# A change to a kernel

A Trainium2 kernel in raw Bass. Each change is traced through the code before it is run; then its result is given, and at the end why.

## The inputs

From the reference program:

~~~python
kernel_name = 'mk_decoder_preln_d2_seqx_r8_1dfb91'
~~~

The reference program's inputs, by name, type and shape:

~~~text
x: float32 [8, 128, 128]
ctx_1024: float32 [8, 128, 128]
mask_Bx1xSxS2_ik1: int32 [8, 1, 128, 128]
L0_attn_W_in: float32 [128, 128]
L0_attn_W_val: float32 [128, 128]
L0_attn_W_q: float32 [128, 128]
L0_attn_W_mix: float32 [4, 128]
L0_attn_W_rout: float32 [128, 128]
L0_attn_W_up: float32 [128, 128]
L0_attn_W_gate: float32 [128, 128]
L0_attn_W_down: float32 [128, 128]
L0_attn_logit_decay: float32 [4, 32]
L0_attn_initial_state: float32 [4, 32]
L0_xattn_Wq: float32 [128, 128]
L0_xattn_bq: float32 [128]
L0_xattn_Wk: float32 [128, 128]
L0_xattn_bk: float32 [128]
L0_xattn_Wv: float32 [128, 128]
L0_xattn_bv: float32 [128]
L0_xattn_Wo: float32 [128, 128]
L0_xattn_bo: float32 [128]
L0_ffn_router_w: float32 [16, 128]
L0_ffn_bias: float32 [16]
L0_ffn_gate_w: float32 [16, 128, 128]
L0_ffn_up_w: float32 [16, 128, 128]
L0_ffn_down_w: float32 [16, 128, 128]
L0_ffn_sh_gate_w: float32 [128, 256]
L0_ffn_sh_up_w: float32 [128, 256]
L0_ffn_sh_down_w: float32 [256, 128]
L1_attn_lt_w_in: float32 [384, 128]
L1_attn_lt_b_in: float32 [384]
L1_attn_lt_w_out: float32 [128, 128]
L1_attn_lt_b_out: float32 [128]
L1_attn_st_w_in: float32 [384, 128]
L1_attn_st_b_in: float32 [384]
L1_attn_st_w_out: float32 [128, 128]
L1_attn_st_b_out: float32 [128]
L1_attn_protos: float32 [8, 128]
L1_attn_fus_w: float32 [128, 256]
L1_attn_fus_b: float32 [128]
L1_ffn_centroids: float32 [8, 128]
L1_ffn_W1: float32 [8, 128, 512]
L1_ffn_b1: float32 [8, 512]
L1_ffn_W2: float32 [8, 512, 128]
L1_ffn_b2: float32 [8, 128]
~~~

## The kernel

This version passes the check below. Parts that the changes do not touch are left out, as marked.

~~~python
from contextlib import ExitStack
import concourse.bass as bass
from concourse import mybir
F32 = mybir.dt.float32
F16 = mybir.dt.float16
BF16 = mybir.dt.bfloat16
I32 = mybir.dt.int32
ALU = mybir.AluOpType
ACT = mybir.ActivationFunctionType
X = mybir.AxisListType.X
B, S, D = 8, 128, 128
H, HD = 16, 8
G, J = 4, 4
# ... lines 14 to 23 left out
HALF = 4
# ... lines 25 to 30 left out
        self.kind, self.i, self.n, self.norm = kind, i, n, norm
def one(ap):
    return ap.rearrange("p a n -> p (a n)")
def program(nc, A, out):
    ctx = ExitStack()
    with ctx:
        def sb(name, shape, dt=F32):
            return ctx.enter_context(nc.sbuf_tensor(name, shape, dt))
# ... lines 39 to 43 left out
        xn = sb("xn", [128, B, D])
# ... lines 45 to 50 left out
        rstd = sb("rstd", [128, B])
# ... lines 52 to 80 left out
        mask_in = sb("mask_in", [128, 2, 2, S], I32)
# ... lines 82 to 88 left out
        v_pad = sb("v_pad", [128, 2, G, 160])
        ones_pad = sb("ones_pad", [128, 160])
        qkT = sb("qkT", [128, 2, 8, S], F16)
        qmT = sb("qmT", [128, 2, G, S], F16)
        smax = sb("smax", [128, 2, H])
        probs = sb("probs", [128, 2, 2, 1024])
# ... lines 95 to 101 left out
        lone = sb("lone", [128, 2, 2])
        lone_x = sb("lone_x", [128, 2, D])
        seg_m = sb("seg_m", [128, 2, 4])
        seg_c = sb("seg_c", [128, 2, SEGS])
        onehot = sb("onehot", [128, 2, SEGS], F16)
        seg_cnt = sb("seg_cnt", [128, 2, SEGS])
        seg_code = sb("seg_code", [128, 2, 2 * BITS, SEGS])
        seg_bits = sb("seg_bits", [128, 2, 2 * BITS])
# ... lines 110 to 116 stand in the diff
        grp = sb("grp", [128, B, 4])
        cmp_a = sb("cmp_a", [128, B * 4, 4])
        cmp_b = sb("cmp_b", [128, B * 4, 4])
        g_rank = sb("g_rank", [128, B, 4])
        g_sel = sb("g_sel", [128, B, 4])
# ... lines 122 to 145 left out
        hid, hid_hi, hid_lo = (a[:, :, :, :].rearrange("p s h (c t) -> p s (h c) t", c=2) for a in (probs, p_hi, p_lo))
        sc = [pb("sc0", 1024), pb("sc1", 1024)]
        bk4, bk5, bk6, bk7 = (pb(f"bk{n}", 512) for n in (4, 5, 6, 7))
# ... lines 149 to 153 left out
        AV, SUMS = bk6[:, 0:128], bk6[:, 128:256]
        own = lambda a: a.rearrange("p (i c) -> p i c", c=40)[:, :, 0:HD]
        ld_x, ld_wa, ld_wb, ld_const = (sem(n) for n in ("ld_x", "ld_wa", "ld_wb", "ld_const"))
        ld_ctx_t, ld_ctx, ld_mask = ([sem(f"{n}_{k}") for k in "ab"] for n in ("ld_ctx_t", "ld_ctx", "ld_mask"))
# ... lines 158 to 162 left out
        ln_stats, ln_step, xn_done, xnT_ps, xnT_sb, x_done, x_end = (
            sem(n) for n in ("ln_stats", "ln_step", "xn_done", "xnT_ps", "xnT_sb", "x_done", "x_end"))
        (a_mix_ps, a_mix, a_mixT, a_sub, a_exp, a_proj, a_sig, a_silu, a_upd, a_scan, a_upg, a_qs, a_rs, a_read,
         a_out) = (
            sem("a_" + n) for n in ("mix_ps", "mix", "mixT", "sub", "exp", "proj", "sig", "silu", "upd", "scan",
                                    "upg", "qs", "rs", "read", "out"))
        qk_ps, v_ps, rope_m, rope_rd, qkv_sb, v_sb = (
            sem(n) for n in ("qk_ps", "v_ps", "rope_m", "rope_rd", "qkv_sb", "v_sb"))
        u_hi, u_lo, u_stack_ps, u_qkT, u_s, u_max, u_mhi, u_m, u_qm_ps, u_qmT = (
            sem("u_" + n) for n in ("hi", "lo", "stack_ps", "qkT", "s", "max", "mhi", "m", "qm_ps", "qmT"))
        u_st, u_exp, u_vpad, u_av, u_rsum, u_norm = (
            sem("u_" + n) for n in ("st", "exp", "vpad", "av", "rsum", "norm"))
        o_ps, given_ps = (sem(n) for n in ("o_ps", "given_ps"))
        (d_seg_ps, d_onehot, d_bits_m, d_bits, d_cnt_ps, d_long, d_short_ps, d_lx, d_short, d_shT_ps,
         d_shT, e_mask, e_q, e_any) = (
            sem(n) for n in ("d_seg_ps", "d_onehot", "d_bits_m", "d_bits", "d_cnt_ps", "d_long",
                             "d_short_ps", "d_lx", "d_short", "d_shT_ps", "d_shT", "e_mask", "e_q", "e_any"))
# ... lines 180 to 186 left out
        XN_B, XN_C, XN_D, XN_F = 8, 16, 24, 40
        XT_B, XT_C, XT_D, XT_F = 2, 6, 8, 12
        LN_B, LN_C, LN_D, LN_F = 2, 6, 8, 16
# ... lines 190 to 193 left out
        KIND = {"cross": 0, "long": 0, "segment": 1, "given": 2}
        OUT_B = 4
        OUT_D = 6
        def cross(i):
            return Pair("cross", i, 2 * i, i)
        def long(j):
            return Pair("long", j, UNITS_D + 4 * j, j)
        def segment(j):
            return Pair("segment", j, UNITS_D + 2 + 4 * j, None)
# ... lines 203 to 209 stand in the diff
            return max((m for m in range(n) if place(m)[1] == place(n)[1]), default=None)
        def stacks_of(p):
            return (q_seg, k_seg, SPLIT_ROWS + BITS) if p.kind == "segment" else (q_stack, k_stack, SPLIT_ROWS)
        def parts(p, s):
            if p.kind == "given":
                return xn[:, slot_of(p) + s, :], ctx_tok[:, p.i % 2, s, :], ctx_tok[:, p.i % 2, s, :]
            return qkv[:, s, 0:D], qkv[:, s, D:2 * D], qkv[:, s, 2 * D:]
        def attention_b(stage):
            n = B // 2
            for t in range(n + 2):
                stage(cross(t) if t < n else None, cross(t - 1) if 0 <= t - 1 < n else None,
                      cross(t - 2) if t >= 2 else None, nxt=cross(t + 1) if t + 1 < n else None,
                      ahead=LN_C if t == n else None, last=LN_C if t == n + 1 else None)
        def attention_de(stage):
            n = B // 2
            order = [pair(j) for j in range(n) for pair in (long, segment)] + [given(j) for j in range(n)]
            count = len(order)
            at = lambda t: order[t] if 0 <= t < count else None
            for t in range(count + 2):
                r, p, q, done = at(t), at(t - 1), at(t - 2), at(t - 3)
                nxt = at(t + 1)
                stage(r, p, q, nxt=nxt if nxt and nxt.kind != "segment" else None,
                      late=done if done and done.kind == "segment" else None,
                      ahead=LN_F if t == count else None, last=LN_F if t == count + 1 else None)
        B_QK, B_V, B_O = 0, 512, 640
        B_LT, B_ST, B_STO, B_FUS = 768, 1152, 1536, 1664
# ... lines 236 to 239 left out
        def _(sp):
            sp.dma_start(x_all[:, :, :], A["x"].rearrange("b s d -> s b d")).then_inc(ld_x, 16)
            sp.dma_start(ident[:, :], A["ident"]).then_inc(ld_const, 16)
            sp.dma_start(wa[:, :], A["wa"]).then_inc(ld_wa, 16)
            sp.dma_start(decay_in[:, :], A["decay"]).then_inc(ld_wa, 16)
            sp.dma_start(bias_in[:, :], A["bias"].partition_broadcast(2)).then_inc(ld_const, 16)
            sp.dma_start(small[:, :], A["small"]).then_inc(ld_const, 16)
            sp.dma_start(wb[:, :], A["wb"]).then_inc(ld_wb, 16)
            sp.dma_start(rope[:, :], A["rope"]).then_inc(ld_wb, 16)
            sp.dma_start(wd[:, :], A["wd"]).then_inc(ld_wb, 16)
            sp.dma_start(lt_bo[:, :], A["lt_bo"]).then_inc(ld_wb, 16)
            sp.dma_start(r_w[:, :], A["r_w"]).then_inc(ld_wb, 16)
            sp.dma_start(r_bias[:, :], A["r_bias"].partition_broadcast(128)).then_inc(ld_wb, 16)
            sp.dma_start(b2_sb[:, :], A["b2"]).then_inc(ld_wb, 16)
            for e in range(DEPTH):
                sp.dma_start(w0[:, e, :], A["w0"][e]).then_inc(ld_w0[e], 16)
            for i in range(B // 2):
                if i >= 2:
                    sp.wait_ge(v_ps, 2 * i - 2)
                sp.dma_start(ctxT[:, i % 2, :, :], A["ctx_t"][i]).then_inc(ld_ctx_t[i % 2], 16)
            with sp.Fori(1, E0ALL // DEPTH) as p:
                for slot in range(DEPTH):
                    sp.wait_ge(c_whi, DEPTH * (p - 1) + slot + 1)
                    sp.wait_ge(c_wlo, DEPTH * (p - 1) + slot + 1)
                    sp.dma_start(w0[:, slot, :], A["w0"][bass.ds(DEPTH * p + slot, 1)].rearrange("a d n -> (a d) n"))\
                      .then_inc(ld_w0[slot], 16)
            def load_pair(i):
                sp.dma_start(ctx_tok[:, i % 2, :, :], A["ctx"][i]).then_inc(ld_ctx[i % 2], 16)
                sp.dma_start(mask_in[:, i % 2, :, :], A["mask"][i]).then_inc(ld_mask[i % 2], 16)
            load_pair(0)
            load_pair(1)
            for e in range(2):
                sp.dma_start(w1[:, e, :], A["w1"][e]).then_inc(ld_w1[e], 16)
            for i in range(2, B // 2):
                sp.wait_ge(u_vpad, given(i - 2).n + 2)
                sp.wait_ge(e_any, 3 * (i - 2) + 1)
                load_pair(i)
            with sp.Fori(1, E1 // 2) as p:
                for slot in range(2):
                    sp.wait_ge(f_wlo, 2 * p - 1 + slot)
                    sp.wait_ge(f_gelu, 16 * p + 8 * slot - 8)
                    sp.dma_start(w1[:, slot, :], A["w1"][bass.ds(2 * p + slot, 1)].rearrange("a d n -> (a d) n"))\
                      .then_inc(ld_w1[slot], 16)
            sp.wait_ge(f_acc, 2 * E1)
            sp.dma_start(out.rearrange("b s d -> s b d"), x_all[:, :, :]).then_inc(stored, 16)
            sp.wait_ge(stored, 16)
        @block.gpsimd
        def _(pool):
            def rsqrt(group, count, at=0):
                var = ln_var[:, 0:count]
                pool.wait_ge(ln_stats, 2 * group + 2)
                pool.sem_inc(wait_held_p, 1)
                pool.tensor_scalar(var, mv[:, at:at + count, 1], EPS, None, ALU.add).then_inc(ln_step, 1)
                pool.wait_ge(ln_step, LN_STEPS * group + 1)
                pool.tensor_tensor(rstd[:, at:at + count], var, minus_half[:, 0:count], ALU.pow).then_inc(ln_step, 1)
                pool.wait_ge(ln_step, LN_STEPS * group + 2)
# ... lines 296 to 298 left out
            rsqrt(0, 4)
            rsqrt(1, 4, at=4)
# ... lines 301 to 303 left out
            pool.memset(v_pad[:, :, :, :], 0.0)
            pool.memset(ones_pad[:, :], 0.0).then_inc(ready, 1)
# ... lines 306 to 310 left out
            pool.memset(own(ones_pad[:, :]), 1.0)
# ... lines 312 to 324 left out
            def copy_values(p, s):
                n = p.n + s
                _, _, v = parts(p, s)
                if p.kind == "cross":
                    pool.wait_ge(v_sb, n + 1)
                elif p.kind == "given":
# ... lines 331 to 333 left out
                if n >= 2:
                    pool.wait_ge(u_av, n - 1)
                pool.sem_inc(wait_held_p, 1)
                pool.tensor_copy(v_pad[:, s, :, :].rearrange("p g (i c) -> p g i c", c=40)[:, :, :, 0:HD],
                                 v.rearrange("p (g i c) -> p g i c", g=G, c=HD)).then_inc(u_vpad, 1)
            def split_low(r, s):
                q_all, k_all, _ = stacks_of(r)
                qq, kk, _ = parts(r, s)
                qs = q_all[:, s, :].rearrange("p (h c) -> p h c", c=SLOT)
                ks = k_all[:, s, :].rearrange("p (h c) -> p h c", c=SLOT)
# ... lines 344 to 354 stand in the diff
                    rsqrt(ahead, 4, at=4)
# ... lines 356 to 368 stand in the diff
            attention_b(stage)
            def gated_low(n, k):
                pool.wait_ge(c_ghi, n + 1)
                pool.tensor_tensor(gated_lo[:, k % DEPTH, :], gated[:, k % DEPTH, :], gated_hi[:, k % DEPTH, :],
                                   ALU.subtract).then_inc(c_glo, 1)
            rsqrt(LN_C + 1, 4)
# ... lines 375 to 387 left out
            rsqrt(LN_D, 2)
            attention_de(stage)
            rsqrt(LN_F + 1, 4)
# ... lines 391 to 396 left out
        def _(act):
            def evac_xT(dst, src, count):
                act.wait_ge(xnT_ps, count)
                act.activation(dst, src, ACT.Copy).then_inc(xnT_sb, 1)
            def evac_parts(ffn, h):
                t, bank = slice(h * 512, (h + 1) * 512), (bk5, bk4)[h][:, :]
# ... lines 403 to 405 left out
            evac_xT(xnT_all[:, 512:1024], bk5[:, :], 2)
# ... lines 407 to 413 left out
            for k, (dst, banks) in enumerate(((cand, (bank_c, bank_d)), (local_gate, (bk4[:, :], bk5[:, :])))):
                for h in range(2):
                    act.wait_ge(a_proj, 3 + 2 * k + h)
                    act.activation(dst[:, h * 512:(h + 1) * 512], banks[h], ACT.Silu).then_inc(a_silu, 1)
# ... lines 418 to 434 left out
            def exp(n, half):
                act.wait_ge(u_st, 2 * n + 2 - half)
                act.activation(probs[:, n % 2, half, :], sc[half][:, :], ACT.Exp, scale=HD ** -0.5).then_inc(u_exp, 1)
            def values_in(r, s):
                if r.n >= 2:
                    act.wait_ge(u_vpad, r.n - 1 + s)
                act.wait_ge(v_ps, r.n + s + 1)
                act.activation(qkv[:, s, 2 * D:], bk6[:, 384:512], ACT.Copy).then_inc(v_sb, 1)
            def inputs(r, s):
                act.wait_ge(u_vpad, r.n - 1 + s)
                act.wait_ge(qk_ps, r.n + s + 1)
                act.activation(qkv[:, s, :], bk5[:, 0:384], ACT.Copy).then_inc(qkv_sb, 1)
            def stacks(n, s):
                act.wait_ge(u_stack_ps, n + 1)
                act.activation(qkT[:, s, :, :].rearrange("p a b -> p (a b)"), bk7h, ACT.Copy).then_inc(u_qkT, 1)
            def stacks_m(n, s):
                act.wait_ge(u_qm_ps, n + 1)
# ... lines 452 to 462 stand in the diff
                if late:
                    act.wait_ge(d_shT_ps, late.i + 1)
                    act.activation(shortT[:, :, :].rearrange("p s t -> p (s t)"), bk4[:, 0:256], ACT.Copy)\
                       .then_inc(d_shT, 1)
                if p:
                    stacks(p.n + 1, 1)
                if r and r.kind in ("long", "segment"):
                    inputs(r, 0)
                if p:
                    stacks_m(p.n, 0)
                    exp(p.n, 1)
                    exp(p.n, 0)
                if r:
                    if r.kind == "cross":
                        values_in(r, 1)
                    stacks(r.n, 0)
                    if r.kind in ("long", "segment"):
                        inputs(r, 1)
                if q and q.kind == "segment":
# ... lines 482 to 494 left out
            act.activation(sg[:, :, :], sg[:, :, :], ACT.Exp, scale=-1.0).then_inc(r_exp, 1)
# ... lines 496 to 553 left out
        def _(pe):
            def transposes(dst, first, count, at=0):
                for k in range(count):
                    pe.wait_ge(xn_done, first + k + 1)
                    mm = pe.transpose(dst[:, k * 128:(k + 1) * 128], xn[:, at + k, :], ident[:, :])
                mm.then_inc(xnT_ps, 1)
# ... lines 560 to 593 left out
            for h in range(2):
# ... lines 595 to 597 left out
                for b in range(HALF):
                    t = slice(h * 512 + b * 128, h * 512 + b * 128 + 128)
                    dst = (bk4, bk5)[h][:, b * 128:(b + 1) * 128]
# ... lines 601 to 617 left out
            def mask_pass(dst, mask, swap):
# ... lines 619 to 621 left out
                else:
                    pe.matmul(wide, ident_b[:, :], mask.unsqueeze(1).to_broadcast([128, G, S]), start=True, stop=True)
            def heads(p, s, half, rows, stationary, moving, swap):
                mask = p.kind == "given"
                if mask:
                    for jj in range(2):
                        mask_pass(sc[half][:, jj * 512:(jj + 1) * 512], mask_b[:, p.i % 2, s, :], swap)
                for g in range(G):
                    for jj in range(2):
                        r = slice(32 * (2 * half + jj), 32 * (2 * half + jj) + rows)
                        mm = pe.matmul(sc[half][:, jj * 512 + g * 128:jj * 512 + (g + 1) * 128],
                                       stationary(r, g), moving(r, g), start=not mask, stop=True,
                                       skip_group_check=mask)
                return mm
            def scores(p, s, half):
                n = p.n + s
                rows = SPLIT_ROWS + BITS if p.kind == "segment" else SPLIT_ROWS
                pe.wait_ge(u_qkT, n + 1)
                if p.kind == "given":
                    pe.wait_ge(e_mask, p.i + 1)
                if half == 0 and n >= 2:
                    pe.wait_ge(u_exp, 2 * n - 2)
                if half == 1 and n >= 1:
                    pe.wait_ge(u_exp, 2 * n - 1)
                heads(p, s, half, rows, lambda r, g: qkT[r, s, g, :], lambda r, g: qkT[r, s, 4 + g, :],
                      False).then_inc(u_s, 1)
            def scores_T(q, s, half, more):
                n = q.n + s
                pe.wait_ge(u_qmT, n + 1)
                if half == 0 and more:
                    pe.wait_ge(u_max, 2 * n + 3)
                heads(q, s, half, SLOT, lambda r, g: qkT[r, s, 4 + g, :], lambda r, g: qmT[r, s, g, :],
                      True).then_inc(u_st, 1)
            def stack_maxima(p, s, following):
                n, q_all = p.n + s, stacks_of(p)[0]
                pe.wait_ge(u_m, n + 1)
                if following:
                    pe.wait_ge(u_qkT, n + 2)
                for g in range(G):
# ... lines 661 to 696 stand in the diff
                    pe.wait_ge(xnT_sb, XT_B + r.i + 1)
                    if s == 1:
                        pe.wait_ge(rope_rd, r.n + 1)
                    context = ctxT[:, r.i % 2, s, :]
                    add_bias(bk5[:, :], B_QK, 512)
                    out_q = bk5[:, :].rearrange("p (a b c) -> p a b c", a=2, b=2)
                    for k, lhs in enumerate((xnT[:, s * S:(s + 1) * S], context)):
                        mm = pe.matmul(out_q[:, :, k, :], lhs,
                                       wb[:, 2 * k * D:2 * (k + 1) * D].rearrange("p (a c) -> p a c", a=2),
                                       start=False, stop=True, skip_group_check=True)
                    mm.then_inc(qk_ps, 1)
                    if s == 1:
                        pe.wait_ge(v_sb, r.n + 1)
                    if q:
                        pe.wait_ge(u_norm, q.n + 1 + s)
                    add_bias(bk6[:, 384:512], B_V, 128)
                    pe.matmul(bk6[:, 384:512], context, wb[:, 4 * D:5 * D], start=False, stop=True,
                              skip_group_check=True).then_inc(v_ps, 1)
                elif r.kind in ("long", "segment"):
                    at, bias = (0, B_LT) if r.kind == "long" else (3, B_ST)
                    pe.wait_ge(xnT_sb, XT_D + r.i + 1)
                    if s == 1 or r.kind == "segment":
                        pe.wait_ge(qkv_sb, r.n + s - UNITS_D)
                    add_bias(bk5[:, 0:384], bias, 384)
                    pe.matmul(bk5[:, 0:384], xnT[:, s * S:(s + 1) * S], wd[:, at * D:(at + 3) * D],
                              start=False, stop=True, skip_group_check=True).then_inc(qk_ps, 1)
                    if s == 1 and r.kind == "long":
                        if r.i >= 1:
                            pe.wait_ge(d_lx, 9 * r.i - 3)
                        if r.i >= 2:
                            pe.wait_ge(x_done, OUT_D + r.i - 1)
                        for k in range(2):
                            mm = pe.matmul(bk4[:, 384 + 8 * k:392 + 8 * k], xnT[:, k * S:(k + 1) * S], wd[:, 10 * D:],
                                           start=True, stop=True)
                        mm.then_inc(d_seg_ps, 1)
            def segments(r):
                pe.wait_ge(d_onehot, r.i + 1)
                for s in range(2):
                    mm = pe.matmul(bk4[:, 400 + 8 * s:408 + 8 * s], ones_f[:, :], onehot[:, s, :],
                                   start=True, stop=True)
                mm.then_inc(d_cnt_ps, 1)
            def outputs(q):
                pe.wait_ge(u_norm, q.n + 2)
                if q.kind == "given":
                    pe.wait_ge(x_done, OUT_D + B // 2)
# ... lines 742 to 746 left out
                if q.kind == "cross":
                    pe.wait_ge(x_done, 2 + q.i)
                    for s in range(2):
                        dst = bk4[:, 256 + 128 * s:384 + 128 * s]
                        add_bias(dst, B_O, 128)
                        mm = pe.matmul(dst, aoT[:, 0, s, :], wb[:, 5 * D:], start=False, stop=True,
                                       skip_group_check=True)
                    mm.then_inc(o_ps, 1)
            def late_projections(late, r):
                pe.wait_ge(u_norm, late.n + 2)
                pe.wait_ge(x_done, OUT_D + late.i)
                if r.kind == "segment":
                    pe.wait_ge(d_lx, 9 * r.i + 6)
                pe.matmul(bk4[:, 0:256], wd[:, 6 * D:7 * D], aoT[:, 0, :, :].rearrange("p s t -> p (s t)"),
                          start=True, stop=True)
                for s in range(2):
                    dst = bk4[:, 256 + 128 * s:384 + 128 * s]
                    add_bias(dst, B_STO, 128)
                    mm = pe.matmul(dst, aoT[:, 1, s, :], wd[:, 7 * D:8 * D], start=False, stop=True,
                                   skip_group_check=True)
                mm.then_inc(d_short_ps, 1)
            def late_transposes(late):
                pe.wait_ge(d_short, late.i + 1)
                pe.wait_ge(d_long, late.i + 1)
# ... lines 771 to 773 left out
            def late_fusion(late):
                pe.wait_ge(d_shT, late.i + 1)
                for s in range(2):
                    dst = bk4[:, 256 + 128 * s:384 + 128 * s]
                    add_bias(dst, B_FUS, 128)
                    pe.matmul(dst, longT[:, s, :], wd[:, 8 * D:9 * D], start=False, stop=False,
                              skip_group_check=True)
                    mm = pe.matmul(dst, shortT[:, s, :], wd[:, 9 * D:10 * D], start=False, stop=True,
                                   skip_group_check=True)
                mm.then_inc(o_ps, 1)
# ... lines 784 to 811 stand in the diff
                    scores(p, 1, 0)
# ... lines 813 to 831 stand in the diff
            pe.wait_ge(made, 4)
            pe.wait_ge(ld_wb, 7 * 16)
            attention_b(stage)
            def logits(ffn, h, weights, width):
                pe.wait_ge(xnT_sb, XT_OF[ffn] + h + 1)
                for b in range(HALF * h, HALF * (h + 1)):
# ... lines 838 to 841 left out
            def gate_up(e, n, k):
# ... lines 843 to 848 left out
                t = slice(h * 512, (h + 1) * 512)
                for bank, c in ((GATE[k % DEPTH], slice(0, 128)), (UP[k % DEPTH], slice(128, 256))):
# ... lines 851 to 854 left out
            def down(n, k):
# ... lines 856 to 860 left out
                for b in range(HALF):
                    t = slice(b * 128, (b + 1) * 128)
                    dst, g_hi, g_lo = (bk4, bk5)[k % 2][:, t], gated_hi[:, k % DEPTH, t], gated_lo[:, k % DEPTH, t]
                    pe.matmul(dst, g_hi, w0_hi[:, slot, 256:384], start=True, stop=False)
                    pe.matmul(dst, g_hi, w0_lo[:, slot, 256:384], start=False, stop=False)
                    mm = pe.matmul(dst, g_lo, w0_hi[:, slot, 256:384], start=False, stop=True)
                mm.then_inc(c_y, 1)
            pe.wait_ge(u_norm, UNITS_D)
# ... lines 869 to 902 left out
            def mixed(n, k, first):
# ... lines 904 to 908 left out
                for b in range(HALF):
                    t = slice(b * 128, (b + 1) * 128)
                    dst = (bk4, bk5)[h][:, t]
                    for fc in range(FC1):
                        c = slice(512 + fc * 128, 512 + (fc + 1) * 128)
                        pe.matmul(dst, hid_hi[:, h, fc, t], w1_hi[:, slot, c], start=b == 0 and fc == 0, stop=False,
                                  skip_group_check=True)
                        pe.matmul(dst, hid_hi[:, h, fc, t], w1_lo[:, slot, c], start=False, stop=False,
                                  skip_group_check=True)
# ... lines 918 to 926 left out
            pe.wait_ge(u_norm, UNITS_D + 24)
# ... lines 928 to 960 left out
        def _(dve):
            def norm_stats(first, count, group, at=0, early=0):
                dve.sem_inc(wait_held, 1)
                for k in range(early, count):
                    op = dve.bn_stats(stats[:, at + k, :], seq(first + k))
                op.then_inc(ln_stats, 1)
                dve.wait_ge(ln_stats, 2 * group + 1)
                dve.sem_inc(wait_held, 1)
                for k in range(count):
                    op = dve.bn_aggr(mv[:, at + k, :], stats[:, at + k, :])
                op.then_inc(ln_stats, 1)
# ... lines 972 to 975 left out
            def norm_apply(first, count, group, at=0, scale=rstd):
                dve.wait_ge(ln_step, LN_STEPS * group + LN_STEPS)
                for k in range(count):
                    dve.tensor_scalar(xn[:, at + k, :], seq(first + k), mv[:, at + k, 0:1],
                                      scale[:, at + k:at + k + 1], ALU.subtract, ALU.mult).then_inc(xn_done, 1)
# ... lines 981 to 1000 left out
            dve.tensor_scalar(bias_lo[:, :], bias_lo[:, :], ident[0:2, 1:2], None, ALU.mult).then_inc(made, 1)
# ... lines 1002 to 1015 left out
            for h in range(2):
                t = slice(h * 512, (h + 1) * 512)
                dve.wait_ge(a_silu, h + 1)
                dve.tensor_tensor(cand[:, t], cand[:, t], wg[:, t], ALU.mult).then_inc(a_upd, 1)
            for h in range(2):
# ... lines 1021 to 1028 left out
                dve.tensor_tensor(wg[:, t], (bank_a, bank_b)[h], states[:, t], ALU.mult).then_inc(a_qs, 1)
                dve.wait_ge(a_proj, 9 + h)
                dve.wait_ge(a_silu, 3 + h)
                dve.tensor_tensor(local_gate[:, t], (bank_c, bank_d)[h], local_gate[:, t], ALU.mult).then_inc(a_upg, 1)
                dve.wait_ge(a_mixT, 1)
                dve.wait_ge(a_rs, h + 1)
                dve.tensor_tensor(states[:, t], (bk6, bk7)[h][:, :], wg[:, t], ALU.mult).then_inc(a_read, 1)
            for h in range(2):
                xs = x_all[:, HALF * h:HALF * (h + 1), :].rearrange("p b d -> p (b d)")
                dve.wait_ge(a_out, h + 1)
                dve.tensor_tensor(xs, (bk4, bk5)[h][:, :], xs, ALU.add).then_inc(x_done, 1)
                if h == 0:
                    dve.wait_ge(x_done, 1)
                    norm_stats(0, 2, LN_B)
            dve.wait_ge(x_done, 2)
# ... lines 1044 to 1052 left out
            def maxima(p, s, half):
                n, (q_all, _, top) = p.n + s, stacks_of(p)
                dve.wait_ge(u_s, 2 * n + half + 1)
                dve.tensor_reduce(smax[:, s, 8 * half:8 * half + 8],
                                  sc[half][:, :].rearrange("p (h k) -> p h k", k=S), X, ALU.max).then_inc(u_max, 1)
# ... lines 1058 to 1062 left out
                dve.tensor_scalar(slots[:, :, :, top], m, -1.0 / MAX_SCALE, None, ALU.mult).then_inc(u_mhi, 1)
                dve.wait_ge(u_mhi, n + 1)
                dve.scalar_tensor_tensor(slots[:, :, :, top + 1], m, -1.0 / MAX_SCALE, slots[:, :, :, top],
                                         ALU.mult, ALU.subtract).then_inc(u_m, 1)
            def normalise(q, s):
                n = q.n + s
                dve.wait_ge(u_av, n + 1)
                dve.reciprocal(inv_sum[:, s, :], SUMS).then_inc(u_rsum, 1)
# ... lines 1071 to 1075 left out
                dve.tensor_tensor(aoT[:, KIND[q.kind], s, :], AV, inv_sum[:, s, :], ALU.mult).then_inc(u_norm, 1)
            def rotate(p, s):
# ... lines 1078 to 1082 left out
                dve.tensor_tensor(rope_s[:, s, :], bk5[:, 256:512], rope[:, 256:512], ALU.mult).then_inc(rope_rd, 1)
                dve.wait_ge(rope_rd, n + 1)
                dve.tensor_tensor(qkv[:, s, 0:2 * D], rope_c[:, s, :], rope_s[:, s, :], ALU.add).then_inc(rope_m, 1)
            def inputs_segment(p):
# ... lines 1087 to 1091 left out
                dve.tensor_reduce(seg_m[:, :, 0], logits, X, ALU.max).then_inc(d_lx, 1)
                dve.wait_ge(d_lx, 9 * i + 1)
                dve.tensor_tensor(seg_c[:, :, :], logits, each(seg_m[:, :, 0]), ALU.is_equal).then_inc(d_lx, 1)
                dve.wait_ge(d_lx, 9 * i + 2)
                dve.tensor_tensor(seg_c[:, :, :], seg_c[:, :, :], falling, ALU.mult).then_inc(d_lx, 1)
                dve.wait_ge(d_lx, 9 * i + 3)
                dve.tensor_reduce(seg_m[:, :, 1], seg_c[:, :, :], X, ALU.max).then_inc(d_lx, 1)
                dve.wait_ge(d_lx, 9 * i + 4)
# ... lines 1100 to 1103 left out
                for s in range(2):
                    op = dve.tensor_tensor(seg_code[:, s, :, :], code,
                                           onehot[:, s:s + 1, :].to_broadcast([128, 2 * BITS, SEGS]), ALU.mult)
                op.then_inc(d_lx, 1)
                dve.wait_ge(d_lx, 9 * i + 5)
# ... lines 1109 to 1118 left out
            def counts(p):
# ... lines 1120 to 1122 left out
                dve.tensor_tensor(seg_cnt[:, :, :], in_each, onehot[:, :, :], ALU.mult).then_inc(d_lx, 1)
                dve.wait_ge(d_lx, 9 * i + 6)
                dve.tensor_reduce(seg_m[:, :, 2], seg_cnt[:, :, :], X, ALU.add).then_inc(d_lx, 1)
            def alone(p):
                i = p.i
                dve.wait_ge(d_lx, 9 * i + 7)
                dve.tensor_scalar(lone[:, :, 0], seg_m[:, :, 2], 1.0, None, ALU.is_equal)
# ... lines 1130 to 1136 stand in the diff
                dve.wait_ge(ld_mask[i % 2], 16 * (i // 2) + 16)
                if i:
                    dve.wait_ge(e_mask, i)
                dve.tensor_scalar(masked[:, :, :], mask_in[:, i % 2, :, :], 0, None, ALU.is_equal).then_inc(e_any, 1)
                dve.wait_ge(e_any, 3 * i + 1)
                dve.tensor_reduce(mask_any[:, :, 0], masked[:, :, :], X, ALU.min).then_inc(e_any, 1)
                dve.wait_ge(e_any, 3 * i + 2)
                dve.tensor_scalar(mask_any[:, :, 1], mask_any[:, :, 0], 0.0, None, ALU.is_equal).then_inc(e_any, 1)
            def inputs_given(p):
                i = p.i
                dve.wait_ge(e_any, 3 * i + 3)
                for s in range(2):
                    op = dve.tensor_scalar(mask_b[:, i % 2, s, :], masked[:, s, :], mask_any[:, s, 1:2], -BIG, ALU.mult,
                                           ALU.mult)
                op.then_inc(e_mask, 1)
            def outputs(q):
                at = bk4[:, 256:512].rearrange("p (s d) -> p s d", s=2)
                if q.kind == "cross":
                    dve.wait_ge(o_ps, q.i + 1)
                    dve.tensor_tensor(both(q.i), at, both(q.i), ALU.add).then_inc(x_done, 1)
                elif q.kind == "given":
                    dve.wait_ge(given_ps, q.i + 1)
                    dve.tensor_tensor(both(q.i), at, both(q.i), ALU.add).then_inc(x_end, 1)
                elif q.kind == "segment":
                    dve.wait_ge(o_ps, OUT_B + q.i + 1)
                    dve.tensor_tensor(both(q.i), at, both(q.i), ALU.add).then_inc(x_done, 1)
            def short_rows(q):
                dve.wait_ge(d_long, q.i + 1)
                for s in range(2):
                    op = dve.scalar_tensor_tensor(short[:, s, :], bk4[:, 256 + 128 * s:384 + 128 * s],
                                                  lone[:, s, 1:2], lone_x[:, s, :], ALU.mult, ALU.add)
                op.then_inc(d_short, 1)
            def low_part(ffn, h):
                t = slice(h * 512, (h + 1) * 512)
# ... lines 1171 to 1174 left out
            def inputs_high(r, s):
                n = r.n + s
                if r.kind == "cross":
                    rotate(r, s)
                    dve.wait_ge(rope_m, n + 1)
                elif r.kind == "given":
                    dve.wait_ge(ld_ctx[r.i % 2], 16 * (r.i // 2) + 16)
                    dve.wait_ge(xn_done, XN_D + 2 * r.norm + s + 1)
                else:
                    dve.wait_ge(qkv_sb, n + 1 - UNITS_D)
                if n >= 2:
# ... lines 1186 to 1191 stand in the diff
                if q:
                    normalise(q, 0)
                if p:
                    maxima(p, 0, 1)
                if r:
                    inputs_high(r, 0)
# ... lines 1198 to 1203 stand in the diff
                    else:
                        dve.wait_ge(x_end, 2)
                    norm_stats(0, 4, ahead, at=4)
                if last:
                    low_part(last, 0)
                if p:
                    maxima(p, 1, 0)
                if late:
                    outputs(late)
                if q:
                    normalise(q, 1)
                if p:
# ... lines 1216 to 1231 stand in the diff
                    inputs_segment(segment(r.i))
                if q and q.kind == "segment":
                    short_rows(q)
                if r and r.kind == "segment":
# ... lines 1236 to 1249 stand in the diff
                    if last == LN_C:
                        dve.wait_ge(x_done, 5)
                    else:
                        dve.wait_ge(x_end, 3)
                    early_stats(4, 2)
# ... lines 1255 to 1257 left out
            norm_apply(0, 2, LN_B)
            attention_b(stage)
            dve.wait_ge(x_done, 2 + B // 2)
            norm_stats(4, 4, LN_C + 1, early=2)
            norm_apply(4, 4, LN_C + 1)
# ... lines 1263 to 1268 left out
            def top(k, values, rest, width):
                for b in range(B):
                    op = dve.max(top8[:, b, :], values[:, b, :])
                link(op)
                link(dve.memset(top8[:, :, k:], SENTINEL))
                for b in range(B):
                    op = dve.match_replace(rest[:, b, :], top8[:, b, :], values[:, b, :], TAKEN)
                link(op)
                link(dve.tensor_scalar(picked[:, :, 0:width], rest[:, :, 0:width], TAKEN, None, ALU.is_equal))
            def gate(n, k):
                dve.wait_ge(c_silu, n + 1)
                dve.tensor_tensor(gated[:, k % DEPTH, :], UP[k % DEPTH], silu_h[:, k % DEPTH, :], ALU.mult)\
                   .then_inc(c_act, 1)
            def add_experts(y, done, weights, e, n, k, h, before):
                dve.wait_ge(y, n + 1)
                if before is not None:
                    dve.wait_ge(done, before + 1)
                for b in range(HALF):
# ... lines 1287 to 1385 left out
            dve.tensor_tensor(gates1[:, :, :], s1, wide, ALU.mult).then_inc(r_gates, 1)
# ... lines 1387 to 1459 left out
~~~

## The check

Each version is built for the chip and then run in the instruction-level simulator with its race detector on. The run must end, and the outputs must be finite and agree with the reference within bounds. A version can fail by a data race, a semaphore race, a deadlock, NaN or inf, wrong values, a read of memory that it has not written, or a refusal by the build. The simulator fills memory that was never written with NaN and refuses most reads of bytes that still belong to an earlier tile.

## Change 1, to the kernel above

~~~diff
--- before.py
+++ after.py
@@ -110,7 +110,7 @@
         masked = sb("masked", [128, 2, S])
         mask_any = sb("mask_any", [128, 2, 2])
         mask_b = sb("mask_b", [128, 2, 2, S], BF16)
-        rstd_any = sb("rstd_any", [128, HALF])
+        rstd_any = sb("rstd_any", [128, B])
         sg = sb("sg", [128, B, E0])
         sg_b = sb("sg_b", [128, B, E0])
         pairs = sb("pairs", [128, B * 4, 6])
@@ -203,7 +203,7 @@
         def given(j):
             return Pair("given", j, UNITS_D + 2 * B + 2 * j, B // 2 + j)
         def slot_of(p):
-            return 2 if p.kind == "given" and p.i % 2 == 0 else 0
+            return (4 if p.kind == "given" else 0) + 2 * (p.i % 2)
         def place(n):
             return (n % 2, n // 2) if n < 4 else (n // 2, n % 2)
         def last_of_half(n):
@@ -344,11 +344,20 @@
                 pool.wait_ge(u_hi, r.n + s + 1)
                 pool.tensor_tensor(qs[:, :, 16:24], heads(qq), qs[:, :, 0:8], ALU.subtract)
                 pool.tensor_tensor(ks[:, :, 8:16], heads(kk), ks[:, :, 0:8], ALU.subtract).then_inc(u_lo, 1)
+            def finish_norm(nxt):
+                at = slot_of(nxt)
+                rsqrt((LN_B if nxt.kind == "cross" else LN_D) + nxt.norm, 2, at=at)
+                if nxt.kind == "given":
+                    pool.wait_ge(e_any, 3 * nxt.i + 3)
+                    pool.tensor_tensor(rstd_any[:, at:at + 2], rstd[:, at:at + 2], mask_any[:, :, 1], ALU.mult)\
+                        .then_inc(e_q, 1)
             def stage(r, p, q, nxt=None, late=None, ahead=None, last=None):
                 if p:
                     copy_values(p, 0)
                 if r:
                     split_low(r, 0)
+                if nxt and not late:
+                    finish_norm(nxt)
                 if p:
                     copy_values(p, 1)
                 if ahead:
@@ -356,13 +365,8 @@
                 if ahead == LN_F:
                     weights1_low(0, 0)
                     weights1_low(1, 1)
-                if nxt:
-                    at = slot_of(nxt)
-                    rsqrt((LN_B if nxt.kind == "cross" else LN_D) + nxt.norm, 2, at=at)
-                    if nxt.kind == "given":
-                        pool.wait_ge(e_any, 3 * nxt.i + 3)
-                        pool.tensor_tensor(rstd_any[:, at:at + 2], rstd[:, at:at + 2], mask_any[:, :, 1], ALU.mult)\
-                            .then_inc(e_q, 1)
+                if nxt and late:
+                    finish_norm(nxt)
                 if r:
                     split_low(r, 1)
             rsqrt(LN_B, 2)
@@ -452,11 +456,10 @@
                 act.activation(qmT[:, s, :, :].rearrange("p a b -> p (a b)"), bk7h[:, 0:512], ACT.Copy)\
                    .then_inc(u_qmT, 1)
             def stage(r, p, q, nxt=None, late=None, ahead=None, last=None):
-                if q:
-                    exp(q.n + 1, 1)
                 if r and r.kind in ("cross", "long"):
                     evac_xT(xnT[:, :], bk5[:, 0:256], (XT_B if r.kind == "cross" else XT_D) + r.i + 1)
                 if q:
+                    exp(q.n + 1, 1)
                     exp(q.n + 1, 0)
                 if r and r.kind == "cross":
                     values_in(r, 0)
@@ -661,36 +664,36 @@
                     mm = pe.transpose(bk7h[:, g * 128:(g + 1) * 128], q_all[:, s, g * 128:(g + 1) * 128],
                                       ident_h[:, :])
                 mm.then_inc(u_qm_ps, 1)
-            FROM_LAST = tuple(reversed(range(J)))
-            def numerators(n, s, r):
-                pe.wait_ge(u_vpad, n + 1)
-                if n >= 1:
-                    pe.wait_ge(u_norm, n)
-                if r and r.kind == "cross":
-                    pe.wait_ge(v_sb, r.n + 2 - s)
-                for i in FROM_LAST:
-                    if i % 2 == 1:
-                        pe.wait_ge(u_exp, 2 * n + 2 - i // 2)
+            def products(s, half, dst, table):
+                for i in (2 * half + 1, 2 * half):
                     for g in range(G):
                         c = slice((i % 2 * G + g) * 128, (i % 2 * G + g + 1) * 128)
-                        pe.matmul(AV[32 * g:32 * g + 32, :], v_pad[:, s, g, 32 * i:32 * i + 32],
-                                  probs[:, s, i // 2, c], start=i == J - 1, stop=i == 0)
-            def sums(n, s):
-                for i in FROM_LAST:
-                    for g in range(G):
-                        c = slice((i % 2 * G + g) * 128, (i % 2 * G + g + 1) * 128)
-                        mm = pe.matmul(SUMS[32 * g:32 * g + 32, :], ones_pad[:, 32 * i:32 * i + 32],
-                                       probs[:, s, i // 2, c], start=i == J - 1, stop=i == 0)
-                mm.then_inc(u_av, 1)
+                        mm = pe.matmul(dst[32 * g:32 * g + 32, :], table(g, 32 * i), probs[:, s, half, c],
+                                       start=dst is AV and i == J - 1, stop=i == 0, skip_group_check=True)
+                return mm
+            def values(n, s, half, r):
+                own_v = lambda g, at: v_pad[:, s, g, at:at + 32]
+                own_one = lambda g, at: ones_pad[:, at:at + 32]
+                if half == 1:
+                    pe.wait_ge(u_vpad, n + 1)
+                    if n >= 1:
+                        pe.wait_ge(u_norm, n)
+                    if r and r.kind == "cross":
+                        pe.wait_ge(v_sb, r.n + 2 - s)
+                pe.wait_ge(u_exp, 2 * n + 2 - half)
+                products(s, half, AV, own_v)
+                mm = products(s, half, SUMS, own_one)
+                if half == 0:
+                    mm.then_inc(u_av, 1)
             def normed(r):
                 if r.kind == "cross":
                     if r.i:
                         pe.wait_ge(rope_rd, r.n)
-                    transposes(bk5[:, 0:256], XN_B + r.n, 2)
+                    transposes(bk5[:, 0:256], XN_B + r.n, 2, at=slot_of(r))
                 else:
                     if r.i:
                         pe.wait_ge(qkv_sb, 4 * r.i)
-                    transposes(bk5[:, 0:256], XN_D + 2 * r.norm, 2)
+                    transposes(bk5[:, 0:256], XN_D + 2 * r.norm, 2, at=slot_of(r))
             def inputs(r, s, q):
                 if r.kind == "cross":
                     pe.wait_ge(ld_ctx_t[r.i % 2], 16 * (r.i // 2) + 16)
@@ -784,28 +787,29 @@
             def stage(r, p, q, nxt=None, late=None, ahead=None, last=None):
                 if p:
                     scores(p, 0, 0)
+                if r and r.kind in ("cross", "long"):
+                    normed(r)
                 if q:
                     scores_T(q, 1, 1, p)
                 if p:
                     stack_T(p, 1)
-                if r and r.kind in ("cross", "long"):
-                    normed(r)
                 if late:
                     late_transposes(late)
+                if r and r.kind != "cross":
+                    inputs(r, 0, q)
                 if q:
                     scores_T(q, 1, 0, p)
                 if p:
                     scores(p, 0, 1)
-                if r:
+                if r and r.kind == "cross":
                     inputs(r, 0, q)
-                    if r.kind == "segment":
-                        segments(r)
+                if r and r.kind == "segment":
+                    segments(r)
                 if q:
-                    numerators(q.n + 1, 1, r)
+                    values(q.n + 1, 1, 1, r)
+                    values(q.n + 1, 1, 0, r)
                 if p:
                     stack_maxima(p, 0, True)
-                if q:
-                    sums(q.n + 1, 1)
                 if late:
                     late_fusion(late)
                 if p:
@@ -813,19 +817,22 @@
                     scores_T(p, 0, 1, True)
                 if r:
                     stack_T(r, 0)
+                    if r.kind != "cross":
+                        inputs(r, 1, q)
                 if p:
                     scores_T(p, 0, 0, True)
                     scores(p, 1, 1)
-                if r:
+                if r and r.kind == "cross":
                     inputs(r, 1, q)
+                if p:
+                    values(p.n, 0, 1, r)
                 if q and q.kind == "segment":
                     late_projections(q, r)
                 elif q and q.kind != "long":
                     outputs(q)
                 if p:
-                    numerators(p.n, 0, r)
+                    values(p.n, 0, 0, r)
                     stack_maxima(p, 1, r)
-                    sums(p.n, 0)
                 if ahead:
                     transposes(bk5[:, :], XN_OF[ahead], 4, at=4)
             pe.wait_ge(ready, 4)
@@ -1130,7 +1137,7 @@
                 dve.tensor_scalar(lone[:, :, 1], seg_m[:, :, 2], 1.0, None, ALU.not_equal).then_inc(d_lx, 1)
                 dve.wait_ge(d_lx, 9 * i + 8)
                 for s in range(2):
-                    op = dve.tensor_scalar(lone_x[:, s, :], xn[:, s, :], lone[:, s, 0:1], None, ALU.mult)
+                    op = dve.tensor_scalar(lone_x[:, s, :], xn[:, slot_of(p) + s, :], lone[:, s, 0:1], None, ALU.mult)
                 op.then_inc(d_lx, 1)
             def masks_given(p):
                 i = p.i
@@ -1186,6 +1193,11 @@
                     back = 2 if r.kind == "cross" or r.kind == "given" and r.i or n < UNITS_D + 2 else 4
                     dve.wait_ge(u_qm_ps, n - back + 1)
                 split_high(r, s)
+            def start_norm(nxt):
+                if nxt.kind == "given":
+                    masks_given(nxt)
+                    dve.wait_ge(x_done, OUT_D + nxt.i + 1)
+                norm_stats(2 * nxt.i, 2, (LN_B if nxt.kind == "cross" else LN_D) + nxt.norm, at=slot_of(nxt))
             def stage(r, p, q, nxt=None, late=None, ahead=None, last=None):
                 if p:
                     maxima(p, 0, 0)
@@ -1198,6 +1210,10 @@
                 if r and r.kind == "segment":
                     segment_rows(r)
                     counts(r)
+                if r and r.kind == "given":
+                    inputs_given(r)
+                if nxt and not late:
+                    start_norm(nxt)
                 if ahead:
                     if ahead == LN_C:
                         dve.wait_ge(x_done, 4)
@@ -1216,16 +1232,14 @@
                     maxima(p, 1, 1)
                 if ahead:
                     norm_apply(0, 4, ahead, at=4)
+                if nxt and late:
+                    start_norm(nxt)
                 if nxt:
+                    at, scale = slot_of(nxt), rstd
                     if nxt.kind == "given":
-                        masks_after = r if r and r.kind == "given" else None
-                        if masks_after:
-                            inputs_given(masks_after)
-                        masks_given(nxt)
-                        dve.wait_ge(x_done, OUT_D + nxt.i + 1)
-                    norm_stats(2 * nxt.i, 2, (LN_B if nxt.kind == "cross" else LN_D) + nxt.norm, at=slot_of(nxt))
-                elif r and r.kind == "given":
-                    inputs_given(r)
+                        dve.wait_ge(e_q, nxt.i + 1)
+                        scale = rstd_any
+                    norm_apply(2 * nxt.i, 2, (LN_B if nxt.kind == "cross" else LN_D) + nxt.norm, at=at, scale=scale)
                 if r:
                     inputs_high(r, 1)
                 if r and r.kind == "long":
@@ -1236,14 +1250,6 @@
                     if q:
                         dve.wait_ge(d_short, q.i + 1)
                     alone(r)
-                if nxt:
-                    at, scale = slot_of(nxt), rstd
-                    if nxt.kind == "given":
-                        dve.wait_ge(e_q, nxt.i + 1)
-                        scale = rstd_any
-                    if r and r.kind == "segment":
-                        dve.wait_ge(d_lx, 9 * r.i + 9)
-                    norm_apply(2 * nxt.i, 2, (LN_B if nxt.kind == "cross" else LN_D) + nxt.norm, at=at, scale=scale)
                 if q and q.kind in ("cross", "given"):
                     outputs(q)
                 if last:
~~~

### Trace

1. Hunks in order.
- `rstd_any` grows to `[128, B]`.
- `slot_of` gives 0 or 2 by parity, and 4 or 6 for given.
- Pool: `finish_norm` runs before `copy_values(p, 1)` when not `late`, else at the old place.
- ACT: `exp(q.n + 1, 1)` follows `evac_xT`.
- PE: `numerators` and `sums` become `products` and `values`. AV and SUMS (bk6) interleave by half, and SUMS has no start. `transposes` gets `at=slot_of(r)`.
- PE stage: `normed` goes second, non-cross `inputs` go earlier, and the p values are split around `late_projections`/`outputs`.
- DVE: `lone_x` reads the slot. `start_norm` and `inputs_given` move up. `norm_apply` precedes `inputs_high(r, 1)`, and the `d_lx 9*r.i+9` wait is gone.

2. Do the SUMS columns accumulate onto stale data? In `values(n, s, 1, r)` the AV products run first. i=3 has `start=dst is AV and i == J - 1` true for g=0..3, at partitions 32g. By the Trainium skill's PSUM page, such a start clears the bits of the whole 2 KiB bank on that quadrant, so all four quadrants of bk6 are clear, columns 128:256 included. SUMS i=3 then overwrites and sets bits, and i=2 adds. In half 0, i=1 and i=0 have no start, and both regions add. `dst is AV` compares the very object passed. The sum is complete.

3. Does another start in bk6 fall between the halves? For q.n+1 the two calls are adjacent. For p.n, `late_projections` or `outputs(q)` lies between them, and their printed destinations are bk4. The cross V write `add_bias(bk6[:, 384:512], ...)` is in `inputs(r, 0, q)`, ahead of both pairs, and in `inputs(r, 1, q)`, between the two pairs. V data is only read afterwards, and clearing bits leaves data. The halves are not torn.

4. Bank conflicts on bk6. The first half waits `u_norm, n`. With n=p.n that is `normalise(q, 1)`, the last DVE reader. Cross also waits `v_sb, r.n + 2 - s`, the ACT reader. DVE reads again only after `u_av`, incremented on the last SUMS matmul of half 0. Exp increments half 1 first: 2n+1, then 2n+2, and the wait `2 * n + 2 - half` matches each.

5. Early `normed(r)`. It writes bk5[:, 0:256]. Cross 1 waits `rope_rd, 2`, both rotations of cross 0. Long 1 waits `qkv_sb, 4`, the evacuations of long 0 and segment 0. It needs `xn_done` from the previous stage's `norm_apply`, which needs `maxima(p, 1, 1)` and pool's `finish_norm`, all in that previous stage. ACT evacuates before `exp(q.n + 1, 1)`, so PE's early `inputs(r, 0)` sees `xnT_sb` without needing `scores_T(q, 1, 0)`. No cycle there. Old xnT readers precede the transposes on PE, whose matmuls complete in program order.

6. Early `inputs(r, 1, q)` for non-cross. It waits `qkv_sb, r.n + 1 - UNITS_D`, from ACT `inputs(r, 0)`. That needs `u_vpad, r.n - 1` (pool's first call in the stage) and, before it on ACT, `stacks(p.n + 1, 1)`, fed by `stack_T(p, 1)` earlier on PE. Long 2 (t=4) also waits `x_done, OUT_D + 1`, from `outputs(late)` of segment 0 in the same stage. DVE reaches that after `maxima(p, 1, 0)`, whose scores precede `stack_T(r, 0)`. It then waits `o_ps`, from `late_fusion`, also earlier. So the wait is met, and it keeps the segment logits in bk4[384:400] off DVE's read. Long 3 (t=6) is the same with segment 1. `inputs` has no printed branch for given.

7. Pool against DVE. Not late: pool does `copy_values(p, 0)`, `split_low(r, 0)`, `finish_norm`. DVE does `inputs_high(r, 0)`, the segment work, then `start_norm`. The order agrees. `counts` needs `segments(r)` on PE, which stands ahead of the q values. PE's `values(q.n + 1, 1, 1, r)` needs `u_vpad` from the previous stage only. Late: both engines do the norm late, and `copy_values(p, 1)` needs `u_av` from the q values, already earlier on PE. No ring of waits forms.

8. The given norms. With count 12, nxt is given 0..3 at t=7..10, and late is None, segment 2, None, segment 3. The waits `x_done` 7, 8, 9, 10 need segments 0..3. Segment 2 is output at t=8, before t=9. Segment 3 is output at t=10, before the late `start_norm`. The groups stay 12..15 in order, after the long groups 8..11.

9. Does the early `inputs_given(r)` overwrite `mask_b[:, i % 2]` while given i-2, which is q, still uses it? At t=10, `scores_T(q, 1, 0)` reads it in the same stage, and `normalise(q, 1)` now comes later on DVE. However, `maxima(p, 0, 1)` has already waited `u_s, 2 * n + 2`, incremented by `scores(p, 0, 1)`, which PE issues after `scores_T(q, 1, 0)`. Matmuls finish in order, so the mask reads are over. The same holds at t=11.

10. `masked` and `mask_any`. `masks_given(nxt)` follows `inputs_given(r)` and waits `e_mask, i`. Pool's read of `mask_any` for the prior given was covered by `e_q` in the prior stage's `norm_apply`. The first `e_any` wait for each given is met by its own `masks_given`.

11. xn slots. Cross 0 and long 0 use 0, like the printed `norm_apply(0, 2, LN_B)`. The LN_D apply is left out, but its pool partner is `rsqrt(LN_D, 2)` with at=0. At t=2i+1, `alone` of segment i reads slot 2*(i%2), where long i sits. `norm_apply` of long i+1 writes the other pair, and given 0 writes 4..5, so the dropped `d_lx` wait protects nothing now. Long i+1 reuses the pair of long i-1, whose `lone_x` read was two stages back, and DVE has since waited higher `d_lx` values.

12. Given 2 rewrites 4..5 at t=9. Given 0 was read by split_high and split_low at t=8, and `maxima(p, 1, 0)` with p=given 0 depends through `u_s`, `u_qkT`, `u_stack_ps` on the finished stacks. At t=12 the ahead `norm_apply(0, 4, LN_F, at=4)` rewrites 6..7 of given 3; the same `maxima(p, 1, 0)` precedes it. `rstd_any[:, 6:8]` lies inside B=8 columns and is written before `e_q`.

13. Probs reuse: `exp(q.n + 1, 1)` waits `u_st` of `scores_T(q, 1, 1)`, issued after the previous stage's values of unit q.n-1. For p.n, `scores_T(p, 0, 1)` follows the values of q.n. qkT: `stacks(r.n, 0)` still follows `exp(p.n, 0)` on ACT, so `scores_T(p, 0, 0)` has read it.

14. Weighing. No fault was met in data, ordering or legality. The riskiest new accesses are the unstarted SUMS products, closed by the AV start per quadrant with nothing else in bk6 between halves, and the early `mask_b` write, closed by `dve.wait_ge(u_s, 2 * n + half + 1)` in `maxima(p, 0, 1)`. Left-out lines carry some doubt, such as the bodies around `stack_T`. The forecast is a pass.

Verdict before the run: it passes the check (chance of passing: 85 in 100).

### Result

The version deadlocked.

~~~text
DeadlockException: Deadlock detected!
simulate(): machine quiescent with 37 timeline(s) still parked — deadlock:
  core 0 I-1107: parked on SemWait { wait: SyncWait { sync_type: semaphore, id: 158, ant_name: Some("u_st"), wait_mode: sem_ge_imm, wait_value: Some(50), wait_reg: None }, receive_overhead_ns: 8 }
  core 0 I-125: parked on SemWait { wait: SyncWait { sync_type: semaphore, id: 160, ant_name: Some("u_vpad"), wait_mode: sem_ge_imm, wait_value: Some(26), wait_reg: None }, receive_overhead_ns: 0 }
[cut]
~~~

## Trying a fix

The printed part of the message shows `u_st` below 50 and `u_vpad` below 26; the rest is cut. The first fits ACT's `exp(24, 0)`, the second SP's `sp.wait_ge(u_vpad, given(i - 2).n + 2)` at i=2, since given 0 is unit 24. At t=9, nxt is given 2 and `late` is None. Pool's moved `finish_norm` waits for `ln_stats` before `copy_values(p, 1)`, the 26th `u_vpad`. DVE's `start_norm` first runs `masks_given`, waiting for `ld_mask[0]` at 32. SP issues that load only after `u_vpad` 26: a ring. DVE thus never reaches `maxima(p, 1, 0)`, whose `u_max` 51 `scores_T(p, 0, 0, True)` needs for `u_st` 50. A repair can free the mask load of the value copy. `mask_in` needs only `e_any`; `u_vpad` protects `ctx_tok`. Splitting the loads keeps the early norm.

~~~diff
--- before.py
+++ after.py
@@ -272,7 +272,8 @@
                 sp.dma_start(w1[:, e, :], A["w1"][e]).then_inc(ld_w1[e], 16)
             for i in range(2, B // 2):
+                sp.wait_ge(e_any, 3 * (i - 2) + 1)
+                sp.dma_start(mask_in[:, i % 2, :, :], A["mask"][i]).then_inc(ld_mask[i % 2], 16)
                 sp.wait_ge(u_vpad, given(i - 2).n + 2)
-                sp.wait_ge(e_any, 3 * (i - 2) + 1)
-                load_pair(i)
+                sp.dma_start(ctx_tok[:, i % 2, :, :], A["ctx"][i]).then_inc(ld_ctx[i % 2], 16)
             with sp.Fori(1, E1 // 2) as p:
                 for slot in range(2):
~~~

Mask 2 now needs only `e_any` 1, reached at t=7, so DVE, Pool and then `u_vpad` 26 can advance. Context 2 is first awaited at t=10. Mask 3 follows it in SP's order and is awaited by the late norm at t=10, when `u_vpad` 26 has long been reached. Each buffer keeps its reuse guard, and counts stay unchanged. The remaining risk is a race in the reordered stages after t=9 that the deadlock hid; a pass is likelier. Chance of passing: 84 in 100.

The patched version passed the check.

The run confirms that splitting SP's loads ends the deadlock in the simulator; the patched version was not run on a chip. The patch cures the fault and gives up no part of the change. SP's one stream still holds mask 3 behind `u_vpad` 26. Another place, not run, is Pool's stage: `copy_values(p, 1)` ahead of `finish_norm(nxt)` for a given `nxt`, which would give up part of Pool's early norm.

## Why change 1 failed

The rule comes from the code's in-order streams: a wait holds back everything after it on its queue, SP's loads included. The kernel before the change had the same SP lines, protected because Pool copied values before `rsqrt`. The Trainium skill's "Debugging Trainium Hangs" lists unsatisfiable semaphore waits as a cause of hangs, so a chip would hang too (not run).

The trace in hindsight. Step 7 went wrong: "No ring of waits forms." It compared Pool with DVE, for the non-late stages checked that the two orders agree, and looked at what DVE's `counts` needs from PE and at the `u_vpad` wait in PE's `values`, but did not ask whether SP waits on `copy_values(p, 1)`, which `finish_norm` now precedes.

Step 8 listed the waits of the given norms as `x_done` 7 to 10 and passed over the wait printed inside `masks_given`, `dve.wait_ge(ld_mask[i % 2], 16 * (i // 2) + 16)`. Step 10 then took it that each given's `e_any` wait is met by its own `masks_given`, which holds only if that load arrives. Step 8 even had `late` as None at t=9.

No step visited SP's loop, where the wait on `u_vpad` stood before `load_pair(i)`. The verdict of step 14 fell with these; its two named risks, SUMS and `mask_b`, did not cause the result, and the patched version passed with both as the change left them.

To carry over. When a block of waits moves ahead of an increment on one engine, list every wait on that increment on all queues, the DMA-issuing one included, and follow what each unblocks, including at the trip where a double-buffered load is first reused.
